# Rescheduling of the kernel tail across TensorE, VectorE, ScalarE and GpSimd, with new PSUM banks for the last feed-forward output and redistributed weight preparation on GpSimd

A Trainium2 kernel in raw Bass, reviewed for correctness before it was run.

## The reference

~~~python
import numpy as np
import jax
import jax.numpy as jnp
def _softmax(x, axis=-1):
    return jax.nn.softmax(x, axis=axis)
def _gelu(x):
    return jax.nn.gelu(x, approximate=True)
def _silu(x):
    return jax.nn.silu(x)
def _sigmoid(x):
    return jax.nn.sigmoid(x)
def _layernorm(x, axis=-1, eps=1e-05):
    m = jnp.mean(x, axis=axis, keepdims=True)
    v = jnp.var(x, axis=axis, keepdims=True)
    return (x - m) / jnp.sqrt(v + eps)
def _scatter_add(tgt, idx, src, axis=0):
    return tgt.at[idx].add(src)
def _segment_sum(src, seg, n):
    return jax.ops.segment_sum(src, seg, n)
kernel_name = 'mk_vit_tower_d1_tok_img768_r4_ecd18a'
def setup_inputs(seed: int=0):
    np.random.seed(seed)
    _w = jnp.asarray
    def _rec_inputs():
        import jax
        import jax.numpy as jnp
        _rk = jax.random.key(seed)
        x = -7.10856e-05 + 0.999911 * jax.random.normal(jax.random.fold_in(_rk, 1), (2, 32, 128, 128), jnp.float32)
        return x
    x = _rec_inputs()
    def _L0_tok_setup():
        import jax, jax.numpy as jnp
        import numpy as np
        B, C, H, W = (8, 32, 128, 128)
        P = 8
        D = 128
        NH, DH = (8, 64)
        M = 512
        L = 2
        DOUT = 192
        INNER = NH * DH
        def _ln(x, g, b, eps=1e-05):
            mu = x.mean(-1, keepdims=True)
            xc = x - mu
            var = (xc * xc).mean(-1, keepdims=True)
            return xc * jax.lax.rsqrt(var + eps) * g + b
        def _forward(im, conv_w, conv_b, ln1_g, ln1_b, qkv_w, out_w, out_b, ln2_g, ln2_b, ff1_w, ff1_b, ff2_w, ff2_b, lnf_g, lnf_b, head_w, head_b):
            b, c, h, w = im.shape
            hp, wp = (h // P, w // P)
            patches = im.reshape(b, c, hp, P, wp, P)
            x = jnp.einsum('bchpwq,dcpq->bhwd', patches, conv_w)
            x = x.reshape(b, hp * wp, -1) + conv_b
            n = hp * wp
            scale = DH ** (-0.5)
            for i in range(ln1_g.shape[0]):
                y = _ln(x, ln1_g[i], ln1_b[i])
                qkv = y @ qkv_w[i]
                q, k, v = jnp.split(qkv, 3, axis=-1)
                to_heads = lambda t: t.reshape(b, n, NH, DH).transpose(0, 2, 1, 3)
                q, k, v = (to_heads(q), to_heads(k), to_heads(v))
                q = jax.nn.softmax(q, axis=-1) * scale
                k = jax.nn.softmax(k, axis=-2)
                ctx = jnp.einsum('bhnd,bhne->bhde', k, v)
                att = jnp.einsum('bhnd,bhde->bhne', q, ctx)
                att = att.transpose(0, 2, 1, 3).reshape(b, n, INNER)
                x = x + att @ out_w[i] + out_b[i]
                y = _ln(x, ln2_g[i], ln2_b[i])
                hdn = jax.nn.gelu(y @ ff1_w[i] + ff1_b[i], approximate=False)
                x = x + hdn @ ff2_w[i] + ff2_b[i]
            return _ln(x, lnf_g, lnf_b) @ head_w + head_b
        key = jax.random.key(seed)
        ks = iter(jax.random.split(key, 32))
        g = lambda shape, s=0.02: (jax.random.normal(next(ks), shape) * s).astype(jnp.float32)
        inp = {'im': jax.random.normal(next(ks), (B, C, H, W), dtype=jnp.float32), 'conv_w': g((D, C, P, P)), 'conv_b': jnp.zeros((D,), jnp.float32), 'ln1_g': jnp.ones((L, D), jnp.float32), 'ln1_b': jnp.zeros((L, D), jnp.float32), 'qkv_w': g((L, D, 3 * INNER)), 'out_w': g((L, INNER, D)), 'out_b': jnp.zeros((L, D), jnp.float32), 'ln2_g': jnp.ones((L, D), jnp.float32), 'ln2_b': jnp.zeros((L, D), jnp.float32), 'ff1_w': g((L, D, M)), 'ff1_b': jnp.zeros((L, M), jnp.float32), 'ff2_w': g((L, M, D)), 'ff2_b': jnp.zeros((L, D), jnp.float32), 'lnf_g': jnp.ones((D,), jnp.float32), 'lnf_b': jnp.zeros((D,), jnp.float32), 'head_w': g((D, DOUT)), 'head_b': jnp.zeros((DOUT,), jnp.float32)}
        return inp
    _L0_tok_all = _L0_tok_setup()
    _L0_tok_in = {k: v for k, v in _L0_tok_all.items() if k in ('conv_w', 'conv_b', 'ln1_g', 'ln1_b', 'qkv_w', 'out_w', 'out_b', 'ln2_g', 'ln2_b', 'ff1_w', 'ff1_b', 'ff2_w', 'ff2_b', 'lnf_g', 'lnf_b', 'head_w', 'head_b')}
    del _L0_tok_all
    def _L0_attn_setup():
        import jax, jax.numpy as jnp
        import numpy as np
        EPS = 1e-06
        H = 12
        def _phi(x):
            return jax.nn.elu(x) + 1.0
        key = jax.random.key(seed)
        k1, k2, k3 = jax.random.split(key, 3)
        B, N, D = (32, 256, 192)
        x = jax.random.normal(k1, (B, N, D), dtype=jnp.float32)
        W_qkv = jax.random.normal(k2, (D, 3 * D), dtype=jnp.float32) * D ** (-0.5)
        W_out = jax.random.normal(k3, (D, D), dtype=jnp.float32) * D ** (-0.5)
        b_out = jnp.zeros((D,), dtype=jnp.float32)
        return {'x': x, 'W_qkv': W_qkv, 'W_out': W_out, 'b_out': b_out}
    _L0_attn_all = _L0_attn_setup()
    _L0_attn_in = {k: v for k, v in _L0_attn_all.items() if k in ('W_qkv', 'W_out', 'b_out')}
    del _L0_attn_all
    def _L0_ffn_setup():
        import math
        import jax, jax.numpy as jnp
        import numpy as np
        EMBED_CHOICES = [96, 144, 192]
        RATIO_CHOICES = [2, 3, 4]
        E_MAX = 192
        H_MAX = 768
        def new_gelu(x):
            c = math.sqrt(2.0 / math.pi)
            return 0.5 * x * (1.0 + jnp.tanh(c * (x + 0.044715 * x * x * x)))
        def _mixed_coeffs(alpha_e, alpha_r):
            h_idx = jnp.arange(H_MAX)
            d_idx = jnp.arange(E_MAX)
            C0 = jnp.zeros((H_MAX, E_MAX), jnp.float32)
            c0b = jnp.zeros((H_MAX,), jnp.float32)
            C1 = jnp.zeros((E_MAX, H_MAX), jnp.float32)
            c1b = jnp.zeros((E_MAX,), jnp.float32)
            for i, e in enumerate(EMBED_CHOICES):
                m_in = (d_idx < e).astype(jnp.float32)
                for j, r in enumerate(RATIO_CHOICES):
                    a = alpha_e[i] * alpha_r[j]
                    m_out = (h_idx < r * e).astype(jnp.float32)
                    C0 = C0 + a * (m_out[:, None] * m_in[None, :])
                    c0b = c0b + a * m_out
                    C1 = C1 + a * (m_in[:, None] * m_out[None, :])
                    c1b = c1b + a * m_in
            return (C0, c0b, C1, c1b)
        key = jax.random.key(seed)
        ks = jax.random.split(key, 6)
        x = jax.random.normal(ks[0], (8, 512, E_MAX), jnp.float32)
        w_fc = jax.random.normal(ks[1], (H_MAX, E_MAX), jnp.float32) * 0.02
        b_fc = jnp.zeros((H_MAX,), jnp.float32)
        w_proj = jax.random.normal(ks[2], (E_MAX, H_MAX), jnp.float32) * 0.02
        b_proj = jnp.zeros((E_MAX,), jnp.float32)
        alpha_e = jax.nn.softmax(jax.random.normal(ks[3], (3,), jnp.float32))
        alpha_r = jax.nn.softmax(jax.random.normal(ks[4], (3,), jnp.float32))
        return {'x': x, 'w_fc': w_fc, 'b_fc': b_fc, 'w_proj': w_proj, 'b_proj': b_proj, 'alpha_e': alpha_e, 'alpha_r': alpha_r}
    _L0_ffn_all = _L0_ffn_setup()
    _L0_ffn_in = {k: v for k, v in _L0_ffn_all.items() if k in ('w_fc', 'b_fc', 'w_proj', 'b_proj', 'alpha_e', 'alpha_r')}
    del _L0_ffn_all
    return {'x': x, 'L0_tok_conv_w': _L0_tok_in['conv_w'], 'L0_tok_conv_b': _L0_tok_in['conv_b'], 'L0_tok_ln1_g': _L0_tok_in['ln1_g'], 'L0_tok_ln1_b': _L0_tok_in['ln1_b'], 'L0_tok_qkv_w': _L0_tok_in['qkv_w'], 'L0_tok_out_w': _L0_tok_in['out_w'], 'L0_tok_out_b': _L0_tok_in['out_b'], 'L0_tok_ln2_g': _L0_tok_in['ln2_g'], 'L0_tok_ln2_b': _L0_tok_in['ln2_b'], 'L0_tok_ff1_w': _L0_tok_in['ff1_w'], 'L0_tok_ff1_b': _L0_tok_in['ff1_b'], 'L0_tok_ff2_w': _L0_tok_in['ff2_w'], 'L0_tok_ff2_b': _L0_tok_in['ff2_b'], 'L0_tok_lnf_g': _L0_tok_in['lnf_g'], 'L0_tok_lnf_b': _L0_tok_in['lnf_b'], 'L0_tok_head_w': _L0_tok_in['head_w'], 'L0_tok_head_b': _L0_tok_in['head_b'], 'L0_attn_W_qkv': _L0_attn_in['W_qkv'], 'L0_attn_W_out': _L0_attn_in['W_out'], 'L0_attn_b_out': _L0_attn_in['b_out'], 'L0_ffn_w_fc': _L0_ffn_in['w_fc'], 'L0_ffn_b_fc': _L0_ffn_in['b_fc'], 'L0_ffn_w_proj': _L0_ffn_in['w_proj'], 'L0_ffn_b_proj': _L0_ffn_in['b_proj'], 'L0_ffn_alpha_e': _L0_ffn_in['alpha_e'], 'L0_ffn_alpha_r': _L0_ffn_in['alpha_r']}
def reference(x, L0_tok_conv_w, L0_tok_conv_b, L0_tok_ln1_g, L0_tok_ln1_b, L0_tok_qkv_w, L0_tok_out_w, L0_tok_out_b, L0_tok_ln2_g, L0_tok_ln2_b, L0_tok_ff1_w, L0_tok_ff1_b, L0_tok_ff2_w, L0_tok_ff2_b, L0_tok_lnf_g, L0_tok_lnf_b, L0_tok_head_w, L0_tok_head_b, L0_attn_W_qkv, L0_attn_W_out, L0_attn_b_out, L0_ffn_w_fc, L0_ffn_b_fc, L0_ffn_w_proj, L0_ffn_b_proj, L0_ffn_alpha_e, L0_ffn_alpha_r):
    import jax
    import jax.numpy as jnp
    def _L0_tok_ref(im, conv_w, conv_b, ln1_g, ln1_b, qkv_w, out_w, out_b, ln2_g, ln2_b, ff1_w, ff1_b, ff2_w, ff2_b, lnf_g, lnf_b, head_w, head_b):
        import jax, jax.numpy as jnp
        import numpy as np
        B, C, H, W = (8, 32, 128, 128)
        P = 8
        D = 128
        NH, DH = (8, 64)
        M = 512
        L = 2
        DOUT = 192
        INNER = NH * DH
        def _ln(x, g, b, eps=1e-05):
            mu = x.mean(-1, keepdims=True)
            xc = x - mu
            var = (xc * xc).mean(-1, keepdims=True)
            return xc * jax.lax.rsqrt(var + eps) * g + b
        def _forward(im, conv_w, conv_b, ln1_g, ln1_b, qkv_w, out_w, out_b, ln2_g, ln2_b, ff1_w, ff1_b, ff2_w, ff2_b, lnf_g, lnf_b, head_w, head_b):
            b, c, h, w = im.shape
            hp, wp = (h // P, w // P)
            patches = im.reshape(b, c, hp, P, wp, P)
            x = jnp.einsum('bchpwq,dcpq->bhwd', patches, conv_w)
            x = x.reshape(b, hp * wp, -1) + conv_b
            n = hp * wp
            scale = DH ** (-0.5)
            for i in range(ln1_g.shape[0]):
                y = _ln(x, ln1_g[i], ln1_b[i])
                qkv = y @ qkv_w[i]
                q, k, v = jnp.split(qkv, 3, axis=-1)
                to_heads = lambda t: t.reshape(b, n, NH, DH).transpose(0, 2, 1, 3)
                q, k, v = (to_heads(q), to_heads(k), to_heads(v))
                q = jax.nn.softmax(q, axis=-1) * scale
                k = jax.nn.softmax(k, axis=-2)
                ctx = jnp.einsum('bhnd,bhne->bhde', k, v)
                att = jnp.einsum('bhnd,bhde->bhne', q, ctx)
                att = att.transpose(0, 2, 1, 3).reshape(b, n, INNER)
                x = x + att @ out_w[i] + out_b[i]
                y = _ln(x, ln2_g[i], ln2_b[i])
                hdn = jax.nn.gelu(y @ ff1_w[i] + ff1_b[i], approximate=False)
                x = x + hdn @ ff2_w[i] + ff2_b[i]
            return _ln(x, lnf_g, lnf_b) @ head_w + head_b
        return _forward(im, conv_w, conv_b, ln1_g, ln1_b, qkv_w, out_w, out_b, ln2_g, ln2_b, ff1_w, ff1_b, ff2_w, ff2_b, lnf_g, lnf_b, head_w, head_b)
    def _L0_attn_ref(x, W_qkv, W_out, b_out):
        import jax, jax.numpy as jnp
        import numpy as np
        EPS = 1e-06
        H = 12
        def _phi(x):
            return jax.nn.elu(x) + 1.0
        B, N, D = x.shape
        d = D // H
        x_ = jnp.pad(x, ((0, 0), (0, 1), (0, 0)))
        qkv = x_ @ W_qkv
        q, k, v = jnp.split(qkv, 3, axis=-1)
        q = q.reshape(B, N + 1, H, d)
        k = k.reshape(B, N + 1, H, d)
        v = v.reshape(B, N + 1, H, d)
        q = _phi(q)
        k = _phi(k)
        kv = jnp.einsum('bshd,bshm->bhdm', k, v)
        z = 1.0 / (jnp.einsum('blhd,bhd->blh', q, k.sum(axis=1)) + EPS)
        out = jnp.einsum('blhd,bhdm,blh->blhm', q, kv, z)
        out = out.reshape(B, N + 1, D)
        out = out @ W_out + b_out
        return out[:, :-1, :]
    def _L0_ffn_ref(x, w_fc, b_fc, w_proj, b_proj, alpha_e, alpha_r):
        import math
        import jax, jax.numpy as jnp
        import numpy as np
        EMBED_CHOICES = [96, 144, 192]
        RATIO_CHOICES = [2, 3, 4]
        E_MAX = 192
        H_MAX = 768
        def new_gelu(x):
            c = math.sqrt(2.0 / math.pi)
            return 0.5 * x * (1.0 + jnp.tanh(c * (x + 0.044715 * x * x * x)))
        def _mixed_coeffs(alpha_e, alpha_r):
            h_idx = jnp.arange(H_MAX)
            d_idx = jnp.arange(E_MAX)
            C0 = jnp.zeros((H_MAX, E_MAX), jnp.float32)
            c0b = jnp.zeros((H_MAX,), jnp.float32)
            C1 = jnp.zeros((E_MAX, H_MAX), jnp.float32)
            c1b = jnp.zeros((E_MAX,), jnp.float32)
            for i, e in enumerate(EMBED_CHOICES):
                m_in = (d_idx < e).astype(jnp.float32)
                for j, r in enumerate(RATIO_CHOICES):
                    a = alpha_e[i] * alpha_r[j]
                    m_out = (h_idx < r * e).astype(jnp.float32)
                    C0 = C0 + a * (m_out[:, None] * m_in[None, :])
                    c0b = c0b + a * m_out
                    C1 = C1 + a * (m_in[:, None] * m_out[None, :])
                    c1b = c1b + a * m_in
            return (C0, c0b, C1, c1b)
        C0, c0b, C1, c1b = _mixed_coeffs(alpha_e, alpha_r)
        W0 = w_fc * C0
        b0 = b_fc * c0b
        h = jnp.einsum('bte,he->bth', x, W0) + b0
        h = new_gelu(h)
        W1 = w_proj * C1
        b1 = b_proj * c1b
        out = jnp.einsum('bth,eh->bte', h, W1) + b1
        return out
    h = _L0_tok_ref(x, L0_tok_conv_w, L0_tok_conv_b, L0_tok_ln1_g, L0_tok_ln1_b, L0_tok_qkv_w, L0_tok_out_w, L0_tok_out_b, L0_tok_ln2_g, L0_tok_ln2_b, L0_tok_ff1_w, L0_tok_ff1_b, L0_tok_ff2_w, L0_tok_ff2_b, L0_tok_lnf_g, L0_tok_lnf_b, L0_tok_head_w, L0_tok_head_b)
    h = h + _L0_attn_ref(_layernorm(h, axis=-1), L0_attn_W_qkv, L0_attn_W_out, L0_attn_b_out)
    h = h + _L0_ffn_ref(_layernorm(h, axis=-1), L0_ffn_w_fc, L0_ffn_b_fc, L0_ffn_w_proj, L0_ffn_b_proj, L0_ffn_alpha_e, L0_ffn_alpha_r)
    return h
_drawn_inputs = setup_inputs
def setup_inputs(seed=0):
    import zlib
    import numpy as np
    out = dict(_drawn_inputs(seed))
    spreads = {'L0_tok_conv_b': (0.0, 0.1),
     'L0_tok_ln1_g': (1.0, 0.6),
     'L0_tok_ln1_b': (0.0, 0.8),
     'L0_tok_out_b': (0.0, 0.1),
     'L0_tok_ln2_g': (1.0, 0.6),
     'L0_tok_ln2_b': (0.0, 0.517),
     'L0_tok_ff1_b': (0.0, 0.346),
     'L0_tok_ff2_b': (0.0, 0.1),
     'L0_tok_lnf_g': (1.0, 0.2),
     'L0_tok_lnf_b': (0.0, 0.1),
     'L0_tok_head_b': (0.0, 0.1),
     'L0_attn_b_out': (0.0, 0.1),
     'L0_ffn_b_fc': (0.0, 0.323),
     'L0_ffn_b_proj': (0.0, 0.1)}
    factors = {'L0_tok_qkv_w': 8.0, 'L0_tok_out_w': 8.0, 'L0_ffn_alpha_r': 3.656}
    for name, (base, spread) in spreads.items():
        noise = np.random.default_rng([zlib.crc32(name.encode()), seed]).standard_normal(out[name].shape)
        drawn = base * np.exp(spread * noise) if base else spread * noise
        out[name] = jnp.asarray(drawn.astype(out[name].dtype))
    for name, factor in factors.items():
        out[name] = (out[name] * factor).astype(out[name].dtype)
    return out
~~~

## The kernel before

This version passed the check below.

Parts that the change does not touch are left out, as marked.

~~~python
from contextlib import ExitStack
import numpy as np
import concourse.bass as bass
from concourse import mybir
F32 = mybir.dt.float32
F32R = mybir.dt.float32r
U8 = mybir.dt.uint8
ALU = mybir.AluOpType
ACT = mybir.ActivationFunctionType
AX_X = mybir.AxisListType.X
P = 128
IMAGES, LAYERS = 2, 2
CHANNELS, SIDE, PATCH = 32, 128, 8
TOKENS = (SIDE // PATCH) ** 2
TILES = TOKENS // P
D = 128
KCONV = CHANNELS * PATCH * PATCH // P
HEADS, DH = 8, 64
INNER = HEADS * DH
PAIRS = INNER // P
FF = 512
FC = FF // P
E = 192
EC = 96
ECH = E // EC
REST = E - P
EP = P + 2 * REST
EPC = EP // P
H3, D3 = 12, 16
HMAX = 768
HC = HMAX // P
EMBED, RATIO = (96, 144, 192), (2, 3, 4)
MIX = len(EMBED) * len(RATIO)
SEG = 48
HSEG, ESEG = HMAX // SEG, E // SEG
EPS_LN, EPS_Z = 1e-5, 1e-6
STEPS = IMAGES * LAYERS
V_ORDER = (0, 2, 1, 3, 4, 6, 5, 7)
COL = {}
# ... lines 40 to 42 left out
NCOL = sum(n for _, n in COL.values())
# ... lines 44 to 47 left out
NROW = _at
CONV_AT = (0, 1, 4, 8, 12, 14, KCONV)
CONV_PIECES = len(CONV_AT) - 1
SECOND_AT = (0, 4, 8, 12, KCONV)
SECOND_PIECES = len(SECOND_AT) - 1
WARM_UP = 5
FC_MIX, PROJ_MIX, BIAS_MIX = 0, EPC * HSEG, EPC * HSEG + HC * (ESEG + 1)
NMIX = BIAS_MIX + ESEG
NALPHA = len(EMBED) + len(RATIO)
ALPHA_AT = P + EC + NCOL
CONV_B_AT = ALPHA_AT + NALPHA
NSMALL = CONV_B_AT + D
def build(nc, small, embed0, patches1, qkv_w, rest_w, rows, mix, fc_w, proj_w, head_w, aqkv_w, aout_w, out):
    with ExitStack() as ctx:
        def sb(name, shape, dt=F32):
            return ctx.enter_context(nc.sbuf_tensor(name, shape, dt))
        def sem(name):
            return ctx.enter_context(nc.semaphore(name))
# ... lines 66 to 113 left out
        def ff1w_all(l):
            return restw[l][:, PAIRS * D:PAIRS * D + FF]
        def ff2w(l, c):
            at = PAIRS * D + FF + c * D
            return restw[l][:, at:at + D]
# ... lines 119 to 143 left out
        ctxs = shared("ctxs", [P, PAIRS, DH])
        cw = shared("cw", [P, PAIRS, D])
        hid = shared("hid", [P, FC, TOKENS])
        qk3m = [b[:, :, 0:2 * E] for b in q]
        qk3e = [b[:].rearrange("p c t -> p (c t)").rearrange("p (t n) -> p t n", t=TILES)[:, :, 0:2 * E] for b in kexp]
        qk3 = [b[:, :, 0:2 * E] for b in ktok]
        v3 = [b[:, :, 0:E] for b in vtok]
        qks3 = [b[:, :, 0:E] for b in qT]
        qz3 = [b[:, :, 0:E] for b in qn]
        hid3 = [patches1_sb[:, HC * i:HC * (i + 1), :] for i in range(IMAGES)]
        kv3 = per_image("kv3", [EC, ECH, EC])
        den3 = per_image("den3", [P, TILES, H3])
        z3 = per_image("z3", [P, TILES, H3])
        qzT3 = per_image("qzT3", [EC, ECH, TOKENS])
        cw3 = per_image("cw3", [EC, ECH, E])
        outs = per_image("outs", [P, TILES, E])
        bank = [ctx.enter_context(nc.psum_tensor(f"bank{i}", [P, 512], F32)) for i in range(8)]
        KB, QB, VB = bank[0:2], bank[2:4], bank[4:6]
        SB_, CB = bank[6], bank[7]
        EMB = [KB, [SB_, CB]]
        XB, WB = [VB[0], QB[1]], [VB[1], SB_]
        FF2, FF2_LAST = KB, VB
        HB = [KB[0], SB_]
        T3, T4 = [KB[1], KB[0]], [SB_, CB]
        FB = [[SB_, CB, KB[0]], [KB[0], KB[1], SB_]]
        loaded = {n: sem(f"loaded_{n}") for n in (
            ["small", "mix", "rows", "fc", "proj", "head", "aqkv", "aout", "qkv1"]
            + [f"embed{j}" for j in range(CONV_PIECES)] + [f"second{j}" for j in range(SECOND_PIECES)]
            + [f"qkv0_{n}" for n in "qkv"] + [f"rest{l}" for l in range(LAYERS)])}
        consts_set = sem("consts_set")
        eps_set = sem("eps_set")
        table_loaded = sem("table_loaded")
        mixing = sem("mixing")
        split_hi, split_lo = ({n: sem(f"{n}_{part}") for n in ("qkv0_q", "qkv0_k", "qkv0_v", "qkv1", "ff1_0", "ff1_1", "aqkv", "fc")}
                              for part in ("hi", "lo"))
        fc_mixed = sem("fc_mixed")
        mixed_weights = sem("mixed_weights")
        conv_done = sem("conv_done")
        x_ready = sems("x_ready")
        moments, rstd_ready, xn_ready, turned, tile0_ready, tile1_ready, norm_ready, yT_lo_ready = (
            sems(n) for n in ("moments", "rstd_ready", "xn_ready", "turned", "tile0_ready", "tile1_ready",
                              "norm_ready", "yT_lo_ready"))
        hi3_ready = [sem(f"hi3_ready{c}") for c in range(EPC)]
# ... lines 187 to 210 left out
        cw3_done, cw3_ready, qz3_turned, qzT3_ready, out3_done, fc_done, hid3_ready, proj_done = (
            sem(n) for n in ("cw3_done", "cw3_ready", "qz3_turned", "qzT3_ready", "out3_done", "fc_done",
                             "hid3_ready", "proj_done"))
        def LN1(l):
            return 2 * l
        def LN2(l):
            return 2 * l + 1
        LNF, LN3, LN4 = 2 * LAYERS, 2 * LAYERS + 1, 2 * LAYERS + 2
        TURNED = {LNF: 3 * LAYERS + 1, LN3: 3 * LAYERS + 3, LN4: 3 * LAYERS + 5}
        TURNED.update({LN1(l): 3 * l + 2 for l in range(LAYERS)})
        TURNED.update({LN2(l): 3 * l + 3 for l in range(LAYERS)})
        LOW = {LN3: 2 * LAYERS + 1, LN4: 2 * LAYERS + 2}
        LOW.update({n: n + 1 for n in range(2 * LAYERS)})
        XN = {n: TILES * n for n in range(LN4 + 1)}
        HALVES = [SB_, CB]
        def hi3_count(i, n):
            return IMAGES * (n - LN3) + i + 1
        THIRDS = {n: slice(j * INNER, (j + 1) * INNER) for j, n in enumerate("qkv")}
# ... lines 229 to 266 left out
        def _(pe):
            PARTS = {"high": (0, 0), "weight_low": (1, 0), "low": (0, 1)}
# ... lines 269 to 296 left out
            def turn_norm1(i, l, banks):
                for t in range(TILES):
                    pe.wait_ge(xn_ready[i], XN[LN1(l)] + t + 1)
                    nc.tensor.transpose(banks[t][:, t * P:(t + 1) * P], xn[i][:, t, 0:D], ident).then_inc(turned[i], 1)
            def turn_norm(i, n, dst):
                for t in range(TILES):
                    pe.wait_ge(xn_ready[i], XN[n] + t + 1)
                    mm = nc.tensor.transpose(dst[:, t * P:(t + 1) * P], xn[i][:, t, 0:D], ident)
                mm.then_inc(turned[i], 1)
            def turn_norm3(i, n, banks):
                for c in range(EPC):
                    rows = (P, REST)[c]
# ... lines 309 to 372 left out
            def ff1(l, i):
                pe.wait_ge(split_lo[f"ff1_{l}"], 1)
                pe.wait_ge(norm_ready[i], 2 * l + 1)
                ff1_part(l, i, 2, "high")
                ff1_part(l, i, 2, "weight_low")
                pe.wait_ge(norm_ready[i], 2 * l + 2)
                ff1_part(l, i, 0, "high")
                ff1_part(l, i, 0, "weight_low")
                pe.wait_ge(yT_lo_ready[i], LOW[LN2(l)])
                ff1_part(l, i, 0, "low")
                ff1_part(l, i, 1, "high")
                ff1_part(l, i, 1, "weight_low")
                ff1_part(l, i, 1, "low").then_inc(ff1_done[i], 1)
                ff1_part(l, i, 2, "low")
                ff1_part(l, i, 3, "high")
                ff1_part(l, i, 3, "weight_low")
                ff1_part(l, i, 3, "low").then_inc(ff1_done[i], 1)
            def ff2(l, i, banks):
                for c, t in ((0, 0), (0, 1), (1, 1), (1, 0), (2, 0), (3, 0), (2, 1), (3, 1)):
                    pe.wait_ge(hid_ready[i], FC * l + c + 1)
                    mm = nc.tensor.matmul(banks[t][:, 0:D], hid[i][:, c, t * P:(t + 1) * P],
                                          ff2w(l, c), start=(c == 0), stop=(c == FC - 1))
                    if c == FC - 1:
                        mm.then_inc(ff2_done[i], 1)
            def head(i):
                pe.wait_ge(loaded["head"], 16)
                pe.wait_ge(norm_ready[i], 2 * LAYERS + 1)
                for t in range(TILES):
                    mm = nc.tensor.matmul(HB[i][:, t * E:(t + 1) * E], yT[i][:, t * P:(t + 1) * P], headw[:],
                                          start=True, stop=True)
                mm.then_inc(head_done, 1)
            def offset_through_head():
                pe.wait_ge(loaded["head"], 16)
                offset = col("lnf_b").to_broadcast([P, P])
                nc.tensor.matmul(KB[1][:, 0:E], offset, headw[:], start=True, stop=True).then_inc(headb_done, 1)
            def parts3(i, which):
                if which == "high":
                    return [(yT3_hi[i], 0, 0), (yT3_hi[i], 1, 0)]
                return [(yT3_lo[i], 0, 0), (yT3_end[i], 0, 1), (yT3_end[i], 1, 1)]
            def product3(dst, i, which, tokens, weights, at, weight_is_left):
                order = parts3(i, which)
                for k, (y, part, c) in enumerate(order):
                    pair = (y[:, tokens], weights[part][:, c, at])
                    left, right = pair[::-1] if weight_is_left else pair
                    mm = nc.tensor.matmul(dst, left, right, start=(which == "high" and k == 0),
                                          stop=(which == "low" and k == len(order) - 1))
                return mm
            def qk3_part(i, t, which):
                return product3(QB[t][:, 0:2 * E], i, which, slice(t * P, (t + 1) * P), aqkvw_parts, slice(0, 2 * E), False)
            def v3_part(i, t, which):
                return product3(VB[t][:, 0:E], i, which, slice(t * P, (t + 1) * P), aqkvw_parts, slice(2 * E, 3 * E), False)
            def wait_norm3(i, n):
                pe.wait_ge(hi3_ready[0], hi3_count(i, n))
            def wait_norm3_low(i, n):
                pe.wait_ge(yT_lo_ready[i], LOW[n])
            def qk3(i):
                pe.wait_ge(split_lo["aqkv"], EPC)
                pe.wait_ge(end_zeroed, 2)
                wait_norm3(i, LN3)
                qk3_part(i, 0, "high")
                qk3_part(i, 1, "high")
                wait_norm3_low(i, LN3)
                for t in range(TILES):
                    qk3_part(i, t, "low").then_inc(qk3_done, 1)
            def k3_over_tokens(i):
                pe.wait_ge(qk3_ready, TILES * i + TILES)
# ... lines 439 to 478 left out
            def proj3(i, c, tiles=range(TILES)):
                pe.wait_ge(hid3_ready, HC * i + c + 1)
                for t in tiles:
                    mm = nc.tensor.matmul(QB[t][:, 0:E], hid3[i][:, c, t * P:(t + 1) * P],
# ... lines 483 to 491 left out
            for s in range(STEPS):
                l, i = divmod(s, IMAGES)
                lp, ip = divmod(s - 1, IMAGES)
                pe.wait_ge(*((split_lo["qkv1"], 3) if l else (split_hi["qkv0_q"], 1)))
                pe.wait_ge(tile0_ready[i], 2 * l + 1)
                q_part(l, i, 0, "high")
# ... lines 498 to 504 left out
                if s == 0:
                    conv(1, 7, 8)
                pe.wait_ge(yT_lo_ready[i], LOW[LN1(l)])
                k_part(l, i, 2, "low")
                k_chunk(l, i, 3).then_inc(k_done[i], 1)
# ... lines 510 to 514 left out
                q_part(l, i, 0, "weight_low")
                q_part(l, i, 0, "low").then_inc(q_done[i], 1)
                q_part(l, i, 1, "weight_low")
                q_part(l, i, 1, "low").then_inc(q_done[i], 1)
                if s == 0:
                    conv(1, 8, 9)
                if l == 0:
                    pe.wait_ge(split_lo["qkv0_v"], 1)
                if s:
                    pe.wait_ge(x_mid[ip], TILES * (lp + 1))
                v_part(l, i, 1, "high")
                v_part(l, i, 0, "high")
                if s:
                    turn_norm(ip, LN2(lp), SB_)
                v_part(l, i, 0, "weight_low")
                v_part(l, i, 0, "low").then_inc(v_done[i], 1)
                v_part(l, i, 1, "weight_low")
                v_part(l, i, 1, "low").then_inc(v_done[i], 1)
                turn_k(l, i)
                if s:
                    ff1(lp, ip)
                else:
                    conv(1, 9, 13)
                for t in range(TILES):
                    context(l, i, t)
                if s:
                    ff2(lp, ip, FF2)
                else:
                    conv(1, 13, KCONV)
                turn_q(l, i, 0)
                if s == 0:
                    pe.wait_ge(x_ready[1], TILES)
                context_out(l, i)
                turn_q(l, i, 1)
                attend(l, i, 0)
                if s < STEPS - 1:
                    turn_norm1(1 - i, (s + 1) // 2, HALVES)
                else:
                    turn_norm(0, LNF, CB)
                attend(l, i, 1)
            offset_through_head()
            head(0)
            turn_norm(1, LN2(1), QB[0])
            ff1(1, 1)
            turn_norm3(0, LN3, T3)
            ff2(1, 1, FF2_LAST)
            qk3(0)
            turn_norm(1, LNF, CB)
            pe.wait_ge(x_new[1], TILES * LAYERS)
            v3_part(0, 0, "high")
            v3_part(0, 0, "low").then_inc(v3_done, 1)
            v3_part(0, 1, "high")
            head(1)
            v3_part(0, 1, "low").then_inc(v3_done, 1)
            k3_over_tokens(0)
            context3(0)
            context_out3(0)
            turn_q3(0)
            turn_norm3(1, LN3, T3)
            attend3(0)
            qk3(1)
            v3_part(1, 0, "high")
            v3_part(1, 0, "low").then_inc(v3_done, 1)
            pe.wait_ge(h2_ready[0], 1)
            v3_part(1, 1, "high")
            turn_norm3(0, LN4, T4)
            v3_part(1, 1, "low").then_inc(v3_done, 1)
            k3_over_tokens(1)
            context3(1)
            pe.wait_ge(split_lo["fc"], EPC)
            wait_norm3(0, LN4)
            wait_norm3_low(0, LN4)
            fc3_chunk(0, 0)
            fc3_chunk(0, 2)
            context_out3(1)
# ... lines 590 to 594 left out
            fc3_chunk(0, 5).then_inc(fc_done, 1)
            pe.wait_ge(mixed_weights, 2)
            for c in range(4):
                proj3(0, c)
# ... lines 599 to 619 left out
        def _(dve):
# ... lines 621 to 628 left out
            def norm_stats(i, n, src, width, ready, count, per_tile):
                for t in range(TILES):
                    add_moments(i, n, src, t, width, ready, count + t * per_tile)
                for t in range(TILES):
                    close_moments(i, n, t, width, t + 1)
            def norm_apply(i, n, src, width):
                dve.wait_ge(rstd_ready[i], n + 1)
                for t in range(TILES):
                    nc.vector.tensor_scalar(xn[i][:, t, 0:width], src[:, t, 0:width], mv[i][:, t, 0:1],
                                            rstd[i][:, t:t + 1], ALU.subtract, ALU.mult).then_inc(xn_ready[i], 1)
            def normf_centre(i):
                for t in range(TILES):
                    dve.wait_ge(moments[i], 2 * TILES * LNF + TILES + t + 1)
                    nc.vector.tensor_scalar(xn[i][:, t, 0:D], x[i][:, t, :], mv[i][:, t, 0:1], None,
                                            ALU.subtract).then_inc(xn_ready[i], 1)
# ... lines 644 to 648 left out
            def norm1_tile0(i, l, bankof):
                g, b = col("ln1_g", l), col("ln1_b", l)
                dve.wait_ge(turned[i], TURNED[LN1(l)] - 1)
                nc.vector.tensor_scalar(yT_hi[i][:, 0:P], bankof[:, 0:P], g, b, ALU.mult, ALU.add).then_inc(tile0_ready[i], 1)
                nc.vector.tensor_scalar(yT[i][:, 0:P], bankof[:, 0:P], g, b, ALU.mult, ALU.add).then_inc(tile0_ready[i], 1)
            def norm1_low(i, l):
                dve.wait_ge(tile0_ready[i], 2 * l + 2)
                dve.wait_ge(tile1_ready[i], 2 * l + 2)
                nc.vector.tensor_tensor(yT_lo[i][:], yT[i][:], yT_hi[i][:].bitcast(F32),
                                        ALU.subtract).then_inc(yT_lo_ready[i], 1)
            def norm2_low(i, l):
                dve.wait_ge(norm_ready[i], 2 * l + 2)
                nc.vector.tensor_tensor(yT_lo[i][:], yT[i][:], yT_hi[i][:].bitcast(F32),
                                        ALU.subtract).then_inc(yT_lo_ready[i], 1)
            def norm3_high(i, n, c, bankof):
                dve.wait_ge(turned[i], TURNED[n] - EPC + c + 1)
                rows = (P, REST)[c]
                nc.vector.tensor_copy((yT3_hi, yT3_end)[c][i][0:rows, :], bankof[0:rows, 0:TOKENS]).then_inc(hi3_ready[c], 1)
            def norm3_low(i, n, c, bankof):
# ... lines 668 to 670 left out
                else:
                    nc.vector.tensor_tensor(yT3_end[i][REST:P, :], bankof[0:REST, 0:TOKENS],
                                            yT3_end[i][0:REST, :].bitcast(F32), ALU.subtract).then_inc(yT_lo_ready[i], 1)
            def weight_low_part(name, n, raw, hi, lo):
                dve.wait_ge(split_hi[name], n)
# ... lines 676 to 744 left out
            def add_ff(l, i, t, banks):
                if t == 0:
                    dve.wait_ge(xb_ready[i], 2 * l + 2)
                dve.wait_ge(ff2_done[i], TILES * l + t + 1)
                nc.vector.tensor_tensor(x[i][:, t, :], banks[t][:, 0:D], xb[i][:, t, :], ALU.add).then_inc(x_new[i], 1)
            def h_from_head(i, t):
                dve.wait_ge(headb_ready, 1)
                dve.wait_ge(rstd_ready[i], LNF + 1)
                dve.wait_ge(head_done, i + 1)
                nc.vector.scalar_tensor_tensor(out=h[i][:, t, :], in0=HB[i][:, t * E:(t + 1) * E], scalar=rstd[i][:, t:t + 1],
                                               in1=headb[:], op0=ALU.mult, op1=ALU.add).then_inc(h_ready[i], 1)
            def phi3_min(i, t):
                dve.wait_ge(qk3_done, TILES * i + t + 1)
                nc.vector.tensor_scalar(qk3m[i][:, t, :], QB[t][:, 0:2 * E], 0.0, None,
                                        ALU.min).then_inc(qk3m_ready, 1)
            def phi3_sum(i, t):
                dve.wait_ge(qk3e_ready, TILES * i + t + 1)
                nc.vector.scalar_tensor_tensor(out=qk3[i][:, t, :], in0=QB[t][:, 0:2 * E], scalar=0.0,
# ... lines 763 to 790 left out
            def v3_to_sbuf(i, t):
                dve.wait_ge(v3_done, TILES * i + t + 1)
                nc.vector.tensor_copy(v3[i][:, t, :], VB[t][:, 0:E]).then_inc(v3_ready, 1)
            def q3_to_sbuf(i):
                dve.wait_ge(qz3_turned, i + 1)
# ... lines 796 to 853 left out
                    for t in range(TILES):
                        x_from_conv(1, t)
                    norm_stats(1, LN1(0), x[1], D, x_ready[1], 1, 1)
                    mix_masks()
                context_scaled(l, i, 1)
                if s < STEPS - 1:
                    norm_apply(1 - i, LN1((s + 1) // 2), x[1 - i], D)
                else:
                    normf_centre(0)
                if s == 0:
                    mix_sum()
                add_attention(l, i, 0)
                if s < STEPS - 1:
                    norm1_tile0(1 - i, (s + 1) // 2, SB_)
                    norm1_low(1 - i, (s + 1) // 2)
                add_moments(i, LN2(l), x[i], 0, D, x_mid[i], TILES * l + 1)
                add_attention(l, i, 1)
                close_moments(i, LN2(l), 0, D, 1)
                add_moments(i, LN2(l), x[i], 1, D, x_mid[i], TILES * l + 2)
                close_moments(i, LN2(l), 1, D, 3)
            head_bias()
            norm_apply(1, LN2(1), x[1], D)
            for t in range(TILES):
                h_from_head(0, t)
            norm_stats(0, LN3, h[0], E, h_ready[0], 1, 1)
            norm2_low(1, 1)
            norm_apply(0, LN3, h[0], E)
            for c in range(EPC):
                norm3_high(0, LN3, c, T3[c])
            for c in range(EPC):
                norm3_low(0, LN3, c, T3[c])
            for t in range(TILES):
                add_ff(1, 1, t, FF2_LAST)
            norm_stats(1, LNF, x[1], D, x_new[1], TILES + 1, 1)
            normf_centre(1)
            phi3_min(0, 0)
            phi3_min(0, 1)
            for t in range(TILES):
                phi3_sum(0, t)
            for t in range(TILES):
                h_from_head(1, t)
            norm_stats(1, LN3, h[1], E, h_ready[1], 1, 1)
            q3_times_k_sum(0)
            kv3_masked(0)
            k3_denominator(0)
            k3_guard(0)
            z3_from_denominator(0)
            z3_apply(0)
            norm_apply(1, LN3, h[1], E)
            norm3_high(1, LN3, 0, T3[0])
            for c in range(EPC):
                norm3_low(1, LN3, c, T3[c])
            add_attention3(0)
            norm_stats(0, LN4, h[0], E, h2_ready[0], 1, 0)
            for t in range(TILES):
                phi3_min(1, t)
            norm_apply(0, LN4, h[0], E)
            for t in range(TILES):
                phi3_sum(1, t)
            v3_to_sbuf(1, 1)
# ... lines 914 to 931 left out
        def _(act):
            def load_table(func):
                nc.scalar.activation(table_in[:], minus_half[:], func).then_inc(table_loaded, 1)
            def norm1_tile1(i, l, bankof):
                g, b = col("ln1_g", l), col("ln1_b", l)
                at = slice(P, 2 * P)
                act.wait_ge(turned[i], TURNED[LN1(l)])
                nc.scalar.activation(yT_hi[i][:, at], bankof[:, at], ACT.Identity, bias=b, scale=g).then_inc(tile1_ready[i], 1)
                nc.scalar.activation(yT[i][:, at], bankof[:, at], ACT.Identity, bias=b, scale=g).then_inc(tile1_ready[i], 1)
            def norm2_high(i, l, bankof):
                act.wait_ge(turned[i], TURNED[LN2(l)])
                nc.scalar.activation(yT_hi[i][:], bankof[:, 0:TOKENS], ACT.Identity, bias=col("ln2_b", l),
                                     scale=col("ln2_g", l)).then_inc(norm_ready[i], 1)
            def norm2_full(i, l, bankof):
                act.wait_ge(turned[i], TURNED[LN2(l)])
                nc.scalar.activation(yT[i][:], bankof[:, 0:TOKENS], ACT.Identity, bias=col("ln2_b", l),
                                     scale=col("ln2_g", l)).then_inc(norm_ready[i], 1)
            def normf(i, bankof):
                act.wait_ge(turned[i], TURNED[LNF])
                nc.scalar.activation(yT[i][:], bankof[:, 0:TOKENS], ACT.Copy, scale=col("lnf_g")).then_inc(norm_ready[i], 1)
            def norm3_high(i, n, c, bankof):
# ... lines 953 to 971 left out
            def v_to_sbuf(l, i, t):
                act.wait_ge(v_done[i], TILES * l + t + 1)
                nc.scalar.activation(vtok[i][:, t, :], VB[t][:], ACT.Copy, scale=DH ** -0.5).then_inc(vtok_even_ready[i], 1)
            def context_scaled(l, i, c):
                act.wait_ge(cw_done[i], l + 1)
# ... lines 977 to 984 left out
            def gelu(l, i):
                for c in range(FC):
                    act.wait_ge(ff1_done[i], 2 * l + c // 2 + 1)
                    src = (SB_ if c < 2 else CB)
                    nc.scalar.activation(hid[i][:, c, :], src[:, (c % 2) * TOKENS:(c % 2 + 1) * TOKENS], ACT.Gelu,
                                         bias=col("ff1_b", l * FC + c)).then_inc(hid_ready[i], 1)
            def phi3_exp(i, t):
                act.wait_ge(qk3m_ready, TILES * i + t + 1)
                nc.scalar.activation(qk3e[i][:, t, :], qk3m[i][:, t, :], ACT.Exp).then_inc(qk3e_ready, 1)
            def v3_to_sbuf(i, t):
                act.wait_ge(v3_done, TILES * i + t + 1)
                nc.scalar.activation(v3[i][:, t, :], VB[t][:, 0:E], ACT.Copy).then_inc(v3_ready, 1)
            def context3_to_sbuf(i):
                act.wait_ge(cw3_done, i + 1)
                nc.scalar.activation(cw3[i][:].rearrange("p c e -> p (c e)"), VB[0][0:EC, 0:ECH * E],
                                     ACT.Copy).then_inc(cw3_ready, 1)
            def gelu3(i):
                act.wait_ge(mixed_weights, 1)
                for hc in range(HC):
                    act.wait_ge(fc_done, HC // 2 * i + hc // 2 + 1)
                    src = FB[i][hc // 2]
                    nc.scalar.activation(hid3[i][:, hc, :], src[:, (hc % 2) * TOKENS:(hc % 2 + 1) * TOKENS],
# ... lines 1007 to 1038 left out
                for c in (0, 2, 3):
                    context_scaled(l, i, c)
                q_to_sbuf(l, i, 1)
                if s < STEPS - 1:
                    norm1_tile1(1 - i, (s + 1) // 2, CB)
                if s == 1:
                    act.wait_ge(loaded["rest1"], 16)
                    weight_high_part("ff1_1", ff1w_all(1), ff1w_parts[1][0][:])
                if s == 2:
                    act.wait_ge(loaded["aqkv"], 16)
                    weight_high_part("aqkv", aqkvw, aqkvw_parts[0][:])
                if s == STEPS - 1:
                    normf(0, CB)
                if s >= 2:
                    act.wait_ge(fc_mixed, s - 1)
                    weight_high_part("fc", fcw[:, s - 2, :], fcw_parts[0][:, s - 2, :])
            norm2_high(1, 1, QB[0])
            norm2_full(1, 1, QB[0])
            gelu(1, 1)
            load_table(ACT.Exp)
            phi3_exp(0, 0)
            normf(1, CB)
            phi3_exp(0, 1)
            for t in range(TILES):
                v3_to_sbuf(0, t)
            context3_to_sbuf(0)
            q3_to_sbuf(0)
            norm3_high(1, LN3, 1, T3[1])
            phi3_exp(1, 0)
            v3_to_sbuf(1, 0)
            phi3_exp(1, 1)
            for c in range(EPC):
                norm3_high(0, LN4, c, T4[c])
            load_table(ACT.Gelu_apprx_tanh)
            context3_to_sbuf(1)
            gelu3(0)
            norm3_high(1, LN4, 1, T4[1])
            gelu3(1)
        @block.gpsimd
        def _(pool):
            def rsqrt(i, n):
                pool.wait_ge(moments[i], 2 * TILES * (n + 1))
                nc.gpsimd.tensor_tensor(rstd[i][:], mv[i][:, :, 1], minus_half[:], ALU.pow).then_inc(rstd_ready[i], 1)
            def after_norm(i, n):
                pool.wait_ge(xn_ready[i], XN[n] + TILES)
            def norm2_low(i, l):
                pool.wait_ge(norm_ready[i], 2 * l + 2)
                nc.gpsimd.tensor_tensor(yT_lo[i][:], yT[i][:], yT_hi[i][:].bitcast(F32),
                                        ALU.subtract).then_inc(yT_lo_ready[i], 1)
            def add_bias(i, name, l, ready, count):
                pool.wait_ge(loaded["rows"], 16)
                pool.wait_ge(ready, count)
                at = ROW[name] + l * D
                nc.gpsimd.tensor_tensor(xb[i][:], x[i][:], rows_sb[:, at:at + D].unsqueeze(1).to_broadcast([P, TILES, D]),
                                        ALU.add).then_inc(xb_ready[i], 1)
            def normalise_q(l, i, t):
                pool.wait_ge(rqsum_ready, TILES * step(l, i) + t + 1)
                nc.gpsimd.tensor_tensor(qn[i][:, t, :].rearrange("p (h d) -> p h d", h=HEADS),
                                        q[i][:, t, :].rearrange("p (h d) -> p h d", h=HEADS),
                                        rqsum[i][:, t, :].unsqueeze(2).to_broadcast([P, HEADS, DH]),
                                        ALU.mult).then_inc(qn_ready[i], 1)
            def add_bias3(i, row, ready, count):
                pool.wait_ge(ready, count)
                nc.gpsimd.tensor_tensor(hb[i][:], h[i][:], row.unsqueeze(1).to_broadcast([P, TILES, E]),
                                        ALU.add).then_inc(hb_ready[i], 1)
            def mix_biases():
                pool.wait_ge(mixing, 3)
                pool.wait_ge(loaded["rows"], 16)
                b_fc = small_sb[:, P + EC + COL["b_fc"][0]:P + EC + COL["b_fc"][0] + HC]
                nc.gpsimd.tensor_tensor(fcb[:], proj_mix[:, :, ESEG], b_fc, ALU.mult)
                b_proj = rows_sb[:, ROW["b_proj"]:ROW["b_proj"] + E].rearrange("p (s n) -> p s n", n=SEG)
                nc.gpsimd.tensor_tensor(projb[:].rearrange("p (s n) -> p s n", n=SEG), b_proj,
                                        bias_mix.unsqueeze(2).to_broadcast([P, ESEG, SEG]),
                                        ALU.mult).then_inc(mixed_weights, 1)
            def mix_fc(c):
                pool.wait_ge(mixing, 3)
                pool.wait_ge(loaded["fc"], 16)
                view = fcw[:, c, :].rearrange("p (s n) -> p s n", n=SEG)
                nc.gpsimd.tensor_tensor(view, view, fc_mix[:, c, :].unsqueeze(2).to_broadcast([P, HSEG, SEG]),
                                        ALU.mult).then_inc(fc_mixed, 1)
            def mix_proj(first, last):
                pool.wait_ge(loaded["proj"], 16)
                for c in range(first, last):
                    view = projw[:, c, :].rearrange("p (s n) -> p s n", n=SEG)
# ... lines 1123 to 1125 left out
                    if c == HC - 1:
                        part.then_inc(mixed_weights, 1)
            def weight_low_part(name, n, raw, hi, lo):
                pool.wait_ge(split_hi[name], n)
                nc.gpsimd.tensor_tensor(lo, raw, hi.bitcast(F32), ALU.subtract).then_inc(split_lo[name], 1)
            def third(w, n):
                at = (1, 0, 2)[n] * INNER
                return w[:, at:at + INNER]
            def qkv1_low_part(n):
                weight_low_part("qkv1", n + 1, third(qkvw[1], n), third(qkvw_parts[1][0], n), third(qkvw_parts[1][1], n))
            def aqkv_low_part(c):
                rows = slice(0, (P, REST)[c])
                weight_low_part("aqkv", 1, aqkvw[rows, c, :], aqkvw_parts[0][rows, c, :], aqkvw_parts[1][rows, c, :])
            def fc_low_part(c):
                rows = slice(0, (P, REST)[c])
                weight_low_part("fc", c + 1, fcw[rows, c, :], fcw_parts[0][rows, c, :], fcw_parts[1][rows, c, :])
            b_out = rows_sb[:, ROW["b_out"]:ROW["b_out"] + E]
            pool.wait_ge(loaded["small"], 16)
            pool.wait_ge(consts_set, 2)
            rsqrt(0, LN1(0))
            after_norm(0, LN1(0))
            for n in "qv":
                weight_low_part(f"qkv0_{n}", 1, qkvw[0][:, THIRDS[n]], qkvw_parts[0][0][:, THIRDS[n]],
                                qkvw_parts[0][1][:, THIRDS[n]])
            for s in range(STEPS):
                l, i = divmod(s, IMAGES)
                lp, ip = divmod(s - 1, IMAGES)
                if l == 0:
                    add_bias(i, "out_b", 0, x_ready[i], TILES)
                else:
                    add_bias(i, "out_b", l, x_new[i], TILES * l)
                if s == 0:
                    weight_low_part("ff1_0", 1, ff1w_all(0), ff1w_parts[0][0][:], ff1w_parts[0][1][:])
                else:
                    if s == 1:
                        qkv1_low_part(0)
                    rsqrt(ip, LN2(lp))
                    after_norm(ip, LN2(lp))
                    if s == 1:
                        qkv1_low_part(1)
                    if s == 2:
                        weight_low_part("ff1_1", 1, ff1w_all(1), ff1w_parts[1][0][:], ff1w_parts[1][1][:])
                    if s == 3:
                        aqkv_low_part(0)
                    norm2_low(ip, lp)
                    add_bias(ip, "ff2_b", lp, x_mid[ip], TILES * (lp + 1))
                    if s == 1:
                        qkv1_low_part(2)
                    else:
                        mix_fc(s - 2)
                        mix_proj(s - 2, s - 1)
                for t in range(TILES):
                    normalise_q(l, i, t)
                rsqrt(1 - i, LN1((s + 1) // 2))
                after_norm(1 - i, LN1((s + 1) // 2))
            aqkv_low_part(1)
            rsqrt(1, LN2(1))
            after_norm(1, LN2(1))
            add_bias(1, "ff2_b", 1, x_mid[1], TILES * LAYERS)
            rsqrt(0, LN3)
            after_norm(0, LN3)
            fc_low_part(0)
            fc_low_part(1)
            rsqrt(1, LNF)
            add_bias3(0, b_out, h_ready[0], TILES)
            mix_biases()
            mix_proj(2, HC)
            rsqrt(1, LN3)
            after_norm(1, LN3)
            add_bias3(1, b_out, h_ready[1], TILES)
            rsqrt(0, LN4)
            after_norm(0, LN4)
            add_bias3(0, projb[:], h2_ready[0], 1)
            rsqrt(1, LN4)
            after_norm(1, LN4)
            add_bias3(1, projb[:], h2_ready[1], 1)
def _chunks(w, rows):
    return np.ascontiguousarray(w.reshape(w.shape[0] // rows, rows, w.shape[1]).transpose(1, 0, 2))
def _ends_twice(w):
    return np.concatenate([w, w[P:]])
def kernel(**inputs):
    import concourse.bacc as bacc
    from concourse.bass_utils import run_bass_kernel_spmd
    a = {k: np.asarray(v) for k, v in inputs.items()}
    T = "L0_tok_"
    g = SIDE // PATCH
    xt = a["x"].reshape(IMAGES, CHANNELS, g, PATCH, g, PATCH).transpose(0, 1, 3, 5, 2, 4)
    xt = xt.reshape(IMAGES, KCONV * P, TOKENS)
    convT = a[T + "conv_w"].reshape(D, KCONV * P).T
    embed0 = _chunks(np.concatenate([convT, xt[0]], axis=1), P)
    patches1 = _chunks(xt[1], P)
    cols = [a[T + n] for n in ("ln1_g", "ln1_b", "ln2_g", "ln2_b")]
    cols += [a[T + "ff1_b"].reshape(LAYERS * FC, P), a[T + "lnf_g"][None], a[T + "lnf_b"][None],
             a["L0_ffn_b_fc"].reshape(HC, P)]
# ... lines 1220 to 1250 left out
    args = {k: nc.dram_tensor(f"in_{k}", v.shape, U8 if v.dtype == np.uint8 else F32, kind="ExternalInput").ap()
            for k, v in host.items()}
    out = nc.dram_tensor("out_tokens", (IMAGES, P, TILES, E), F32, kind="ExternalOutput").ap()
# ... lines 1254 to 1258 left out
~~~

## The change

The change shortens the tail by letting image 0's linear-attention stage (norm, q/k, v products) run ahead of image 1's last feed-forward output. To free the `VB` banks for v, that output moves to `SB_` and `CB`, with a new `ff2_last` that finishes one token tile at a time as the gelu releases each bank. VectorE and ScalarE are reordered to match. GpSimd takes `mix_fc`, `fc_low_part(0)` and `aqkv_low_part(1)` earlier, and spreads `mix_proj` and `mix_biases` over later gaps.

~~~diff
--- before.py
+++ after.py
@@ -161,9 +161,9 @@
         KB, QB, VB = bank[0:2], bank[2:4], bank[4:6]
         SB_, CB = bank[6], bank[7]
         EMB = [KB, [SB_, CB]]
         XB, WB = [VB[0], QB[1]], [VB[1], SB_]
-        FF2, FF2_LAST = KB, VB
+        FF2, FF2_LAST = KB, [SB_, CB]
         HB = [KB[0], SB_]
         T3, T4 = [KB[1], KB[0]], [SB_, CB]
         FB = [[SB_, CB, KB[0]], [KB[0], KB[1], SB_]]
         loaded = {n: sem(f"loaded_{n}") for n in (
@@ -393,8 +393,16 @@
                     mm = nc.tensor.matmul(banks[t][:, 0:D], hid[i][:, c, t * P:(t + 1) * P],
                                           ff2w(l, c), start=(c == 0), stop=(c == FC - 1))
                     if c == FC - 1:
                         mm.then_inc(ff2_done[i], 1)
+            def ff2_last(l, i):
+                for t in range(TILES):
+                    pe.wait_ge(hid_ready[i], FC * l + FC // 2 * (t + 1))
+                    for c in range(FC):
+                        pe.wait_ge(hid_ready[i], FC * l + c + 1)
+                        mm = nc.tensor.matmul(FF2_LAST[t][:, 0:D], hid[i][:, c, t * P:(t + 1) * P],
+                                              ff2w(l, c), start=(c == 0), stop=(c == FC - 1))
+                    mm.then_inc(ff2_done[i], 1)
             def head(i):
                 pe.wait_ge(loaded["head"], 16)
                 pe.wait_ge(norm_ready[i], 2 * LAYERS + 1)
                 for t in range(TILES):
@@ -554,19 +562,18 @@
                 attend(l, i, 1)
             offset_through_head()
             head(0)
             turn_norm(1, LN2(1), QB[0])
+            turn_norm3(0, LN3, T3)
             ff1(1, 1)
-            turn_norm3(0, LN3, T3)
-            ff2(1, 1, FF2_LAST)
             qk3(0)
-            turn_norm(1, LNF, CB)
-            pe.wait_ge(x_new[1], TILES * LAYERS)
             v3_part(0, 0, "high")
             v3_part(0, 0, "low").then_inc(v3_done, 1)
             v3_part(0, 1, "high")
+            v3_part(0, 1, "low").then_inc(v3_done, 1)
+            ff2_last(1, 1)
+            turn_norm(1, LNF, CB)
             head(1)
-            v3_part(0, 1, "low").then_inc(v3_done, 1)
             k3_over_tokens(0)
             context3(0)
             context_out3(0)
             turn_q3(0)
@@ -871,26 +878,26 @@
                 close_moments(i, LN2(l), 0, D, 1)
                 add_moments(i, LN2(l), x[i], 1, D, x_mid[i], TILES * l + 2)
                 close_moments(i, LN2(l), 1, D, 3)
             head_bias()
-            norm_apply(1, LN2(1), x[1], D)
             for t in range(TILES):
                 h_from_head(0, t)
             norm_stats(0, LN3, h[0], E, h_ready[0], 1, 1)
-            norm2_low(1, 1)
+            norm_apply(1, LN2(1), x[1], D)
             norm_apply(0, LN3, h[0], E)
             for c in range(EPC):
                 norm3_high(0, LN3, c, T3[c])
             for c in range(EPC):
                 norm3_low(0, LN3, c, T3[c])
+            norm2_low(1, 1)
+            phi3_min(0, 0)
+            phi3_min(0, 1)
+            for t in range(TILES):
+                phi3_sum(0, t)
             for t in range(TILES):
                 add_ff(1, 1, t, FF2_LAST)
             norm_stats(1, LNF, x[1], D, x_new[1], TILES + 1, 1)
             normf_centre(1)
-            phi3_min(0, 0)
-            phi3_min(0, 1)
-            for t in range(TILES):
-                phi3_sum(0, t)
             for t in range(TILES):
                 h_from_head(1, t)
             norm_stats(1, LN3, h[1], E, h_ready[1], 1, 1)
             q3_times_k_sum(0)
@@ -1056,12 +1063,12 @@
             norm2_full(1, 1, QB[0])
             gelu(1, 1)
             load_table(ACT.Exp)
             phi3_exp(0, 0)
-            normf(1, CB)
             phi3_exp(0, 1)
             for t in range(TILES):
                 v3_to_sbuf(0, t)
+            normf(1, CB)
             context3_to_sbuf(0)
             q3_to_sbuf(0)
             norm3_high(1, LN3, 1, T3[1])
             phi3_exp(1, 0)
@@ -1157,9 +1164,14 @@
                 if s == 0:
                     weight_low_part("ff1_0", 1, ff1w_all(0), ff1w_parts[0][0][:], ff1w_parts[0][1][:])
                 else:
                     if s == 1:
+                        pool.wait_ge(yT_lo_ready[1], LOW[LN1(0)])
                         qkv1_low_part(0)
+                    if s == 2:
+                        mix_fc(0)
+                    if s == 3:
+                        fc_low_part(0)
                     rsqrt(ip, LN2(lp))
                     after_norm(ip, LN2(lp))
                     if s == 1:
                         qkv1_low_part(1)
@@ -1170,32 +1182,34 @@
                     norm2_low(ip, lp)
                     add_bias(ip, "ff2_b", lp, x_mid[ip], TILES * (lp + 1))
                     if s == 1:
                         qkv1_low_part(2)
-                    else:
-                        mix_fc(s - 2)
-                        mix_proj(s - 2, s - 1)
+                    if s == 2:
+                        mix_fc(1)
+                    if s == 3:
+                        aqkv_low_part(1)
                 for t in range(TILES):
                     normalise_q(l, i, t)
                 rsqrt(1 - i, LN1((s + 1) // 2))
-                after_norm(1 - i, LN1((s + 1) // 2))
-            aqkv_low_part(1)
+                if s < STEPS - 1:
+                    after_norm(1 - i, LN1((s + 1) // 2))
             rsqrt(1, LN2(1))
-            after_norm(1, LN2(1))
-            add_bias(1, "ff2_b", 1, x_mid[1], TILES * LAYERS)
             rsqrt(0, LN3)
             after_norm(0, LN3)
-            fc_low_part(0)
+            add_bias(1, "ff2_b", 1, x_mid[1], TILES * LAYERS)
             fc_low_part(1)
             rsqrt(1, LNF)
             add_bias3(0, b_out, h_ready[0], TILES)
-            mix_biases()
-            mix_proj(2, HC)
+            mix_proj(0, 2)
             rsqrt(1, LN3)
             after_norm(1, LN3)
+            mix_proj(2, 4)
             add_bias3(1, b_out, h_ready[1], TILES)
             rsqrt(0, LN4)
             after_norm(0, LN4)
+            mix_biases()
+            mix_proj(4, HC)
+            pool.wait_ge(mixed_weights, 2)
             add_bias3(0, projb[:], h2_ready[0], 1)
             rsqrt(1, LN4)
             after_norm(1, LN4)
             add_bias3(1, projb[:], h2_ready[1], 1)
~~~

## The check

The check is the build for the chip, then a run in the instruction-level simulator with its race detector on. The run must end, and the outputs must be finite and agree with the reference within bounds. The ways it can end:

A. it passes
B. a data race: two accesses to the same memory (SBUF, PSUM or DRAM) that nothing orders, a PSUM bank conflict among them
C. a semaphore race: a wait that different increments can meet, or an increment or clear that is not ordered with a wait and can change what the wait sees
D. deadlock or hang: instructions wait on each other for ever, whether the build finds the cycle, the simulator stops, or the run times out
E. NaN or inf turns up in an output or on the way
F. wrong values: finite, but they differ from the reference by more than the check allows
G. a read of memory that was never written or still holds another tile's data, or an access out of bounds
H. the build refuses the kernel: no space, an operand or instruction that the hardware rules do not allow, or a check of the builder such as low-precision accumulation
I. the chip stops the program with an error

## The review, before the run

**PSUM `SB_`/`CB`, the riskiest part.** `ff1(1,1)` fills both banks. `gelu` reads chunks 0,1 from `SB_` and chunks 2,3 from `CB`. `ff2_last` now overwrites those banks.
- It guards tile t with `pe.wait_ge(hid_ready[i], FC * l + FC // 2 * (t + 1))`, which is 6 for t=0 and 8 for t=1. At 6, chunks 0 and 1 have been read and `SB_` is free; ScalarE may still read `CB`, a different bank. At 8, `CB` is free.
- `add_ff` waits for `ff2_done[1]` at 3 and then 4, and `ff2_last` increments once per tile, so VectorE reads `SB_` while TensorE writes `CB`.
- Each bank holds one accumulation group, and chunk order per tile is still 0 to 3.

**Reuse of these banks.** `turn_norm(1, LNF, CB)` waits on `xn_ready[1]`. `normf_centre(1)` waits for `moments[1]` at 2·2·4+2+t+1, so both `add_moments` have run, and they wait for `x_new[1]` at 3 and 4. Both `add_ff` reads are therefore over. `head(1)` into `SB_` waits for `norm_ready[1]` at 5, further down the same chain.

**Removed `x_new` wait.** It protected `VB` from the old `FF2_LAST`. The earlier `VB` readers, attention and context, are closed by the `xn_ready[1]` wait in `turn_norm(1, LN2(1), QB[0])`.

**`QB[0]`.** `qk3(0)` follows `ff1(1,1)`, which waits for `norm_ready[1]` at 4, so both ScalarE reads are done.

**`KB`.** `turn_norm3(0, LN3, T3)` is earlier, but `xn_ready[0]` for LN3 follows `h_from_head(0)`, which read `KB[0]` and waited for `headb_ready`. The order runs through `h_ready`, `moments` and `rstd_ready`.

**Deadlock.**
- VectorE runs `h_from_head(0)`, stats, `norm_apply(1)`, `norm_apply(0)`, the LN3 splits, then `norm2_low(1,1)`.
- TensorE runs both transposes, then `ff1`, which needs `yT_lo_ready[1]` at 4. Nothing before `norm2_low` needs `ff1`.
- `phi3_sum(0)` needs `phi3_exp`, which follows `gelu(1,1)` and `qk3(0)`. Neither needs `add_ff`.
- `normf(1)` on ScalarE follows `v3_to_sbuf(0,t)`, and TensorE finishes v before `ff2_last`. No cycle.

**GpSimd `rstd` reuse.** Dropping `after_norm(0, LNF)` is safe: `rsqrt(0, LN3)` waits for `moments[0]` at 24, behind `h_ready[0]`. Dropping `after_norm(1, LN2(1))` is safe: `rsqrt(1, LNF)` is behind `ff2_done` and `x_new`.

**GpSimd counts.**
- `mix_fc` runs for 0 and 1, both at s=2; ScalarE waits for `fc_mixed` at 1 and 2.
- `fc_low_part(0)` at s=3 waits for `split_hi["fc"]` at 1, from the end of ScalarE's s=2, which needs nothing from GpSimd's s=3. Parts 0 and 1 bring `split_lo["fc"]` to 2. `aqkv` also reaches 2.
- `mix_proj` covers (0,2), (2,4), (4,6), each chunk once.
- `mixed_weights` is 1 after `mix_biases` and 2 after chunk 5; the new self-wait at 2 orders `projb` before `add_bias3`.
- `gelu3(0)` now waits until GpSimd passes `after_norm(0, LN4)`; nothing before that needs `gelu3`.

**New wait at s=1.** `yT_lo_ready[1]` reaches 1 in `norm1_low(1, 0)` at VectorE's s=0. Its rstd came from GpSimd's own s=0. The next increment is GpSimd's own, at s=2.

**`xb[1]`.** `add_bias(1, "ff2_b", ...)` waits for `x_mid[1]` at 4, and `add_ff` waits for `xb_ready[1]` at 4.

**Numerics and space.** The arithmetic, accumulation order, operand shapes and allocations are unchanged.

**Least trusted place.** `fc_low_part(0)` at s=3 writes `fcw_parts[1]` earlier than before, and its allocation is not shown. If it shared bytes with layer-1 weights this would race, but `fcw_parts[0]` was already written at s=2. Similarly, `mix_fc(0)` now precedes `rsqrt(1, LN2(0))` and relies on `mixing` reaching 3 early; `mix_masks` and `mix_sum` both run at s=0.

Chances: A 0.86, B 0.06, C 0.01, D 0.04, E 0.005, F 0.01, G 0.005, H 0.005, I 0.005.

Forecast: A.

## The result

The version passed the check.

## An earlier try

An earlier version of this change failed with a data race:

~~~text
RaceCondition: Single-core race (core 0)
READ(projb) without proper synchronization with prior op WRITE(projb) which is Pool instruction #58, but this READ is only synchronized with Pool instructions through #56.
Prior Instruction I-1853 :  PL TensorTensor out=[dt.float32@projb_set:[[192, 128], [1, 192]]] in=[dt.float32@rows_sb_set+896:[[1088, 128], [1, 192]], dt.float32@coef_set+62:[[66, 128], [1, 4], [0, 48]]] op=AluOpType.mult  update:S[mixed_weights]++1
Current Instruction I-1858 :  PL TensorTensor wait:S[h2_ready0]>=1 out=[dt.float32@hb0_set:[[384, 128], [1, 384]]] in=[dt.float32@h0_set:[[384, 128], [1, 384]], dt.float32@projb_set:[[192, 128], [0, 2], [1, 192]]] op=AluOpType.add  update:S[hb_ready0]++1
~~~

From that version to this one:

~~~diff
--- before.py
+++ after.py
@@ -1202,18 +1202,19 @@
             mix_proj(0, 2)
             rsqrt(1, LN3)
             after_norm(1, LN3)
             mix_proj(2, 4)
             add_bias3(1, b_out, h_ready[1], TILES)
             rsqrt(0, LN4)
             after_norm(0, LN4)
             mix_biases()
             mix_proj(4, HC)
+            pool.wait_ge(mixed_weights, 2)
             add_bias3(0, projb[:], h2_ready[0], 1)
             rsqrt(1, LN4)
             after_norm(1, LN4)
             add_bias3(1, projb[:], h2_ready[1], 1)
 def _chunks(w, rows):
     return np.ascontiguousarray(w.reshape(w.shape[0] // rows, rows, w.shape[1]).transpose(1, 0, 2))
 def _ends_twice(w):
     return np.concatenate([w, w[P:]])
 def kernel(**inputs):
~~~

## Which parts matter

Each of these was run through the same check:

- the change without its part at lines 558 to 875 (from `ff1(1, 1)`) of the kernel before: failed with a data race ("RaceCondition: Single-core race (core 0) / WRITE(xn1) without proper synchronization with prior op READ(xn1) which is PE instruction #437, but this WRITE is only synchronized with PE instructions through #436. / Prior Instruction I-678 :  PE Matmult wait:S[xn_ready1]>=7 out=[dt.float32@bank2_set:[[512, 128], [1, 128]]] in=[dt.float32@small_sb_set:[[382, 128], [1, 128]], dt.float32@xn1_set:[[384, 128], [1, 128]]] start_tensor_calc=True stop_tensor_calc=True is_transpose=True tile_size=(128, 128) tile_position=(0, 0) ")
- the change without its part at lines 1161 to 1176 (from `qkv1_low_part(0)`) of the kernel before: deadlocked ("DeadlockException: Deadlock detected! / simulate(): machine quiescent with 26 timeline(s) still parked — deadlock: /   core 0 I-1332: parked on SemWait { wait: SyncWait { sync_type: semaphore, id: 237, ant_name: Some("qk3_done"), wait_mode: sem_ge_imm, wait_value: Some(1), wait_reg: None }, receive_overhead_ns: 7 }")

## Why

The pass rests on ordering; no product, chunk order or table changes.

**`projb` on GpSimd.** The earlier try shows this place decides. Before the change, `mix_biases()` came ahead of `rsqrt(1, LN3)` and `after_norm(1, LN3)`. The wait in `after_norm` is met by VectorE, whose `norm_apply` waits on `rstd_ready`. So it told GpSimd that its own later `rsqrt`, and everything before it, had completed. That ordered the `projb` write ahead of `add_bias3(0, projb[:], ...)` without a wait meant for it.

The change moved `mix_biases()` behind `after_norm(0, LN4)`, and the free ordering went. The detector said the read was "only synchronized with Pool instructions through #56" while the write was #58. `mix_biases` issues two instructions, for `fcb` and then `projb`. If waits carry no number, #56 is `rsqrt(0, LN4)`. The added `pool.wait_ge(mixed_weights, 2)` closes it: `mix_biases` and chunk `HC - 1` of `mix_proj` give one increment each, so 2 needs both. Both precede the wait in GpSimd's order, so it cannot hang.

**Weight splits.** `EPC` is 2, and TensorE's `qk3(0)` starts with `pe.wait_ge(split_lo["aqkv"], EPC)`. The passing version issues `aqkv_low_part(0)` and `aqkv_low_part(1)` at s = 3. The run without the part from line 1161 loses the new call at s = 3, while the old one after the loop stays deleted. On VectorE, `phi3_min(0, 0)` comes after `norm2_low(1, 1)` and waits for `qk3_done` at 1. On TensorE that increment lies inside `qk3(0)`, behind the `aqkv` wait. On GpSimd only one call is left, so the count stops at 1. The text shows VectorE's kind of wait, `qk3_done` with value 1. `split_lo["fc"]` would stop at 1 as well; TensorE's wait on it lies further on.

**Order of the tails.** The run without the part at lines 558 to 875 mixes old and new. It appears to keep the old `norm_apply(1, LN2(1), x[1], D)` at 875 beside the new one after `norm_stats`. The racing read waits `xn_ready1>=7`, which is `XN[LN2(1)] + 0 + 1`, the first transpose of `turn_norm(1, LN2(1), QB[0])`. TensorE issues `head(0)` just before it, and VectorE's last knowledge of TensorE there is `head_done`. A second `norm_apply` after `h_from_head(0, t)` fits "only synchronized with PE instructions through #436". The writer is not printed, so this is an inference.

In the full version `xn[1]` is written next by `normf_centre(1)`, behind `add_ff`, whose `ff2_done` wait is met by increments that come after those transposes on TensorE.

**`SB_` and `CB`.** For t = 0, `ff2_last` waits for `hid_ready[1]` at 4 + 2 = 6, so gelu has left `SB_`. Its inner waits reach 8 before t = 1, so gelu has left `CB` too. Without the outer wait, the first matmul would start at 5 while gelu may still read chunk 1 from `SB_` (not run).

**Cycles a slip would make (no run shows them).**
- TensorE keeps `ff1(1, 1)` ahead of `turn_norm3(0, LN3, T3)`. It then waits for `norm2_low(1, 1)`, which VectorE places after `norm3_high(0, ...)`, which needs the transposes behind `ff1`.
- ScalarE keeps `normf(1, CB)` ahead of `phi3_exp(0, 1)`. It then waits on a transpose that needs `add_ff`, which VectorE places after `phi3_sum(0, 1)`.

**Not settled.** No run tests the `ff2_last` waits, the removal of the `x_new` wait or the new `yT_lo_ready[1]` wait alone. The last looks like pacing: nothing `qkv1_low_part(0)` reads comes from it. Both partial runs break matched pairs of edits, so they do not show that the new order is itself required.

## On a chip

The Trainium skill's PSUM page says a bank touched by two engines at once in the same 32-partition quadrant raises an error and can return wrong data, so on a chip the `SB_` and `CB` hand-overs rest on the semaphore chains in the code. The GPSIMD page describes stale reads where another core wrote the partitions; `projb` is written and read over the same partitions, so nothing shown says whether the earlier try would have failed there. Whether the new order is faster, and how the split float32r products round on silicon, rests on nothing shown.

## The review in hindsight

The forecast was right. The step that decided it is the line "`mixed_weights` is 1 after `mix_biases` and 2 after chunk 5; the new self-wait at 2 orders `projb` before `add_bias3`", exactly the wait whose absence failed the earlier try. The counts of two for `aqkv` and `fc` also match what the deadlocked run lost.

There is one real gap. For the dropped `after_norm` calls, the review checked only reuse of `rstd`. Those waits also tell GpSimd that its own earlier writes are complete, and losing such a return path, when `mix_biases()` moved behind `after_norm(0, LN4)`, is what raced in the earlier try. The conclusion still holds: the other GpSimd write read back there, `fcw`, goes through ScalarE by `split_hi["fc"]`, which the review quoted.

The least-trusted place, the allocation of `fcw_parts[1]`, was reasonable with those lines left out; the passing run raised no race there, and no partial run tests it alone. A smaller point: the wait at 8 for t = 1 adds nothing, since the inner loop for t = 0 already reached 8.

## What to carry to other kernels

When work moves along one engine's queue, look for values that engine writes and later reads itself. A wait on another engine may have been the only thing proving the write complete, and moving the write past that wait loses the proof, as `projb` showed. When a call moves from one place to another, count the increments over the whole program against the largest wait: losing one `aqkv_low_part` call parked the machine behind a different semaphore, `qk3_done`.
